# A change to a kernel

A Trainium2 kernel in raw Bass. Each change is traced through the code before it is run; then its result is given, and at the end why.

## The kernel

This version passes the check below. Parts that the changes do not touch are left out, as marked.

~~~python
from contextlib import ExitStack
import numpy as np
import concourse.bass as bass
from concourse import mybir
P = 128
OWN = P - 1
D = 256
H = 4
C = D // H
KD = D // P
BATCH = 31
ROWS = 32
VALS = D + H
BIG = float(2.0 ** 100)
LEAKY = 0.2
NORM_EPS = 1e-12
LN_EPS = 1e-5
SUM_EPS = 1e-16
F32 = mybir.dt.float32
BF16 = mybir.dt.bfloat16
I32 = mybir.dt.int32
ALU = mybir.AluOpType
ACT = mybir.ActivationFunctionType
class Shapes:
    def __init__(self, nodes, edges, attrs):
        self.nodes, self.edges, self.attrs = nodes, edges, attrs
        self.tiles = -(-edges // OWN)
        self.blocks = -(-nodes // P)
        self.rows = self.blocks * P
        self.cols = self.tiles * OWN + 1
        self.ka = -(-attrs // 32) * 16
        self.front, self.behind = self.rows - 2, self.rows - 1
        assert nodes <= self.rows - 2
class Lane:
    def __init__(self, sem):
        self.sem, self.count, self.program, self.seen = sem, 0, [], {}
    def _add(self, build, after, sem, step):
        waits = []
        for mark in after:
            if mark is not None and self.seen.get(id(mark[0]), 0) < mark[1]:
                self.seen[id(mark[0])] = mark[1]
                waits.append(mark)
        self.program.append((waits, build, sem, step))
    def do(self, build, after=()):
        self._add(build, after, self.sem, 1)
        self.count += 1
        return self.sem, self.count
    def dma(self, build, slot, after=()):
        self._add(build, after, slot.sem, 16)
        slot.count += 16
        return slot.sem, slot.count
    def hold(self, after):
        self._add(None, after, None, 0)
    def play(self, eng):
        for waits, build, sem, step in self.program:
            for s, value in waits:
                eng.wait_ge(s, value)
            if build is not None:
                build(eng).then_inc(sem, step)
class Slot:
    def __init__(self, sem):
        self.sem, self.count = sem, 0
class Phase:
    def __init__(self, nc, name):
        self.nc, self.name, self.stack = nc, name, ExitStack()
    def __enter__(self):
        self.stack.__enter__()
        self.pe, self.dve, self.act, self.pool, self.sp = (
            Lane(self.sem(n)) for n in ("pe", "dve", "act", "pool", "sp"))
        return self
    def sb(self, name, shape, dtype=F32):
        return self.stack.enter_context(self.nc.sbuf_tensor(f"{self.name}_{name}", shape, dtype))
    def psum(self, name):
        return self.stack.enter_context(self.nc.psum_tensor(f"{self.name}_{name}", [P, 512], F32))
    def sem(self, name):
        return self.stack.enter_context(self.nc.semaphore(f"{self.name}_{name}_done"))
    def slots(self, name, n):
        return [Slot(self.sem(f"{name}{i}")) for i in range(n)]
    def __exit__(self, kind, *rest):
        if kind is None:
            with self.nc.Block() as block:
                for start, lane in ((block.tensor, self.pe), (block.vector, self.dve), (block.scalar, self.act),
                                    (block.gpsimd, self.pool), (block.sync, self.sp)):
                    start(lane.play)
        return self.stack.__exit__(kind, *rest)
def rows_of(table, index):
    return dict(in_=table, in_offset=bass.IndirectOffsetOnAxis(ap=index, axis=0))
def constants(nc, keep, t, s):
    k = {}
    def sb(name, shape, dtype=F32):
        k[name] = keep.enter_context(nc.sbuf_tensor(name, shape, dtype))
        return k[name]
    ident = sb("ident", [P, P])
    slot_of = sb("slot_of", [P, P])
    upto = sb("upto", [P, P])
    run_end = sb("run_end", [P, s.tiles])
    src = sb("src_sb", [P, s.tiles], I32)
    dst = sb("dst_sb", [P, s.tiles], I32)
    weight = sb("weight_sb", [P, s.tiles])
    last_row = sb("last_row", [P, s.blocks], I32)
    has_edge = sb("has_edge", [P, s.blocks])
    groups = -(-s.tiles // P)
    with Phase(nc, "setup") as ph:
        pe, dve, pool, sp = ph.pe, ph.dve, ph.pool, ph.sp
        load = ph.slots("load", 5)
        got_src = sp.dma(lambda e: e.dma_start(src[:], t["src_cols"]), load[0])
        got_dst = sp.dma(lambda e: e.dma_start(dst[:], t["dst_cols"]), load[0])
        got_w = sp.dma(lambda e: e.dma_start(weight[:], t["weight_cols"]), load[0])
        z = pool.do(lambda e: e.memset(ident[:], 0.0))
        m_id = pool.do(lambda e: e.affine_select(
            out=ident[:], in_=ident[:], compare_op=ALU.not_equal, fill=1.0, base=0,
            pattern=[[-1, P]], channel_multiplier=1), [z])
        iota = ph.sb("iota", [P, P])
        m_io = pool.do(lambda e: e.iota(iota[:], pattern=[[1, P]], base=0, channel_multiplier=0,
                                        allow_small_or_imprecise_dtypes=True))
        a = pool.do(lambda e: e.iota(slot_of[:], pattern=[[1, P]], base=0, channel_multiplier=0,
                                     allow_small_or_imprecise_dtypes=True))
        a = pool.do(lambda e: e.memset(slot_of[:, 0:1], float(P - 1)), [a])
        b = pool.do(lambda e: e.memset(upto[:], 1.0))
        b = pool.do(lambda e: e.affine_select(
            out=upto[:], in_=upto[:], compare_op=ALU.is_ge, fill=0.0, base=0,
            pattern=[[1, P]], channel_multiplier=-1), [b])
        b = pool.do(lambda e: e.memset(upto[:, 0:1], 1.0), [b])
        d_int = [ph.sb(f"d_int{i}", [P, P], I32) for i in range(2)]
        d_f = [ph.sb(f"d_f{i}", [P, P]) for i in range(2)]
        same = [ph.sb(f"same{i}", [P, P]) for i in range(2)]
        ends = [ph.sb(f"ends{i}", [P, P]) for i in range(2)]
        turned = ph.psum("turned")
        zero = [dve.do(lambda e, x=x: e.memset(x[:], 0.0)) for x in same + ends]
        same_m = zero[:2]
        copied = [None, None]
        pe_read = [zero[2], zero[3]]
        for g in range(groups):
            n, u = min(P, s.tiles - g * P), g % 2
            m = sp.dma(lambda e, g=g, n=n, u=u: e.dma_start(d_int[u][0:n, :], t["dst_rows"][g * P:g * P + n, :]),
                       load[1 + u], [copied[u]])
            m = copied[u] = dve.do(lambda e, n=n, u=u: e.tensor_copy(d_f[u][0:n, :], d_int[u][0:n, :]), [m, same_m[u]])
            m = same_m[u] = dve.do(lambda e, n=n, u=u: e.tensor_tensor(
                same[u][0:n, 0:P - 1], d_f[u][0:n, 1:P], d_f[u][0:n, 0:P - 1], ALU.is_equal), [m, same_m[u]])
            m = dve.do(lambda e, n=n, u=u: e.tensor_tensor_scan(
                ends[u][0:n, ::-1], same[u][0:n, ::-1], iota[0:n, ::-1], 0.0, ALU.mult, ALU.max),
                [m, m_io, pe_read[u]])
            m = pe_read[u] = pe.do(lambda e, n=n, u=u: e.transpose(
                turned[:, u * P:u * P + n], ends[u][0:n, :], ident[0:n, 0:n]), [m, m_id])
            dve.do(lambda e, g=g, n=n, u=u: e.tensor_copy(
                run_end[:, g * P:g * P + n], turned[:, u * P:u * P + n]), [m])
            pe_read[u] = (dve.sem, dve.count)
        sp.hold([got_src, got_dst, got_w])
    return k
def single_rows(nc, keep, t, s):
    batches = -(-s.tiles // BATCH)
    singles = keep.enter_context(nc.sbuf_tensor("singles", [1, batches, H * ROWS + 1], F32))
    with Phase(nc, "single") as ph:
        dve, sp = ph.dve, ph.sp
        ends = ph.sb("ends", [1, 2, s.tiles], I32)
        endf = ph.sb("endf", [1, 2, s.tiles])
        pen = ph.sb("pen", [1, s.tiles])
        load = ph.slots("load", 1)[0]
        sp.dma(lambda e: e.dma_start(ends[:, 0, :], t["dst_cols"][0:1, :]), load)
        m = sp.dma(lambda e: e.dma_start(ends[:, 1, :], t["dst_cols"][P - 1:P, :]), load)
        z = dve.do(lambda e: e.memset(singles[:], -BIG))
        m = dve.do(lambda e: e.tensor_copy(endf[:], ends[:]), [m])
        m = dve.do(lambda e: e.tensor_tensor(pen[:], endf[:, 0, :], endf[:, 1, :], ALU.not_equal), [m])
        m = dve.do(lambda e: e.tensor_scalar(pen[:], pen[:], -BIG, None, ALU.mult), [m])
        for j in range(batches):
            n = min(BATCH, s.tiles - j * BATCH)
            for h in range(H):
                dve.do(lambda e, j=j, n=n, h=h: e.tensor_copy(
                    singles[:, j, ROWS * h + 1:ROWS * h + 1 + n], pen[:, j * BATCH:j * BATCH + n]), [m, z])
    return singles
class RunSums:
    GROUP = 4
    RING = 4
    def __init__(self, ph, k, s, width, table):
        self.ph, self.k, self.s, self.width, self.table = ph, k, s, width, table
        self.mask = ph.sb("run_mask", [P, self.RING, P])
        self.vals = ph.sb("vals", [P, self.RING, width])
        self.out = [ph.psum("sum0"), ph.psum("sum1")]
        self.rows = ph.sb("sum_rows", [P, 2, self.GROUP, width])
        self.stores = ph.slots("store", 2)
        self.product, self.evac, self.stored = {}, {}, {}
        self.view = table.rearrange("(t p) c -> p t c", p=P)
    def make_mask(self, i):
        k, u = self.k, i % self.RING
        return self.ph.dve.do(lambda e: e.scalar_tensor_tensor(
            self.mask[:, u, :], k["slot_of"][:], k["run_end"][:, i:i + 1], k["upto"][:], ALU.is_le, ALU.mult),
            [self.product.get(i - self.RING)])
    def carry(self, i, after, scale=None):
        act, dve, v = self.ph.act, self.ph.dve, self.vals
        w, u = self.width, i % self.RING
        if i == 0:
            return dve.do(lambda e: e.memset(v[0:1, u, :], 0.0), after)
        prev = self.out[(i - 1) % 2]
        m = act.do(lambda e: e.activation(v[0:1, u, :], prev[0:1, 0:w], ACT.Copy), after + [self.product[i - 1]])
        if scale is None:
            return m
        row = v[0:1, u, 0:D].rearrange("p (h c) -> p h c", h=H)
        m = dve.do(lambda e: e.tensor_tensor(row, row, scale.unsqueeze(2).to_broadcast([1, H, C]), ALU.mult), [m])
        return dve.do(lambda e: e.tensor_tensor(v[0:1, u, D:w], v[0:1, u, D:w], scale, ALU.mult), [m])
    def sum(self, i, after):
        ph, w, u = self.ph, self.width, i % self.RING
        out = self.out[i % 2]
        self.product[i] = ph.pe.do(lambda e: e.matmul(
            out[:, 0:w], self.mask[:, u, :], self.vals[:, u, :], start=True, stop=True),
            after + [self.evac.get(i - 2)])
    def keep(self, i):
        ph, w, grp, out = self.ph, self.width, self.GROUP, self.out[i % 2]
        g, q = i // grp, i % grp
        self.evac[i] = ph.act.do(lambda e: e.activation(
            self.rows[:, g % 2, q, :], out[:, 0:w], ACT.Copy), [self.product[i], self.stored.get(g - 2)])
        if q == grp - 1 or i == self.s.tiles - 1:
            self.stored[g] = ph.sp.dma(lambda e: e.dma_start(
                self.view[:, g * grp:g * grp + q + 1, :], self.rows[:, g % 2, 0:q + 1, :]),
                self.stores[g % 2], [self.evac[i]])
    def finish(self):
        self.ph.sp.hold([(x.sem, x.count) for x in self.stores])
def edge_pass_weighted(nc, k, t, s, table):
    with Phase(nc, "e0") as ph:
        pe, dve, act, pool, sp = ph.pe, ph.dve, ph.act, ph.pool, ph.sp
        NX = 6
        x = ph.sb("x", [P, NX, D])
        got = ph.slots("x", NX)
        sums = RunSums(ph, k, s, D, table)
        ident = k["ident"]
        load = ph.slots("load", 1)[0]
        num = ph.sb("num", [P, s.tiles], I32)
        part = ph.sb("part", [P, s.tiles], I32)
        hi = ph.sb("hi", [P, s.tiles])
        lo = ph.sb("lo", [P, s.tiles])
        iota = ph.sb("iota", [P, P], BF16)
        one_hi = ph.sb("one_hi", [P, 2, s.blocks], BF16)
        one_lo = ph.sb("one_lo", [P, 2, P], BF16)
        count = ph.psum("count")
        m = sp.dma(lambda e: e.dma_start(num[:], t["dst_next_cols"]), load)
        m1 = dve.do(lambda e: e.tensor_scalar(part[:], num[:], P.bit_length() - 1, None, ALU.arith_shift_right), [m])
        m_hi = dve.do(lambda e: e.tensor_copy(hi[:], part[:]), [m1])
        m2 = dve.do(lambda e: e.tensor_scalar(part[:], num[:], P - 1, None, ALU.bitwise_and), [m_hi])
        m_lo = dve.do(lambda e: e.tensor_copy(lo[:], part[:]), [m2])
        m_io = pool.do(lambda e: e.iota(iota[:], pattern=[[1, P]], base=0, channel_multiplier=0,
                                        allow_small_or_imprecise_dtypes=True))
        counted = {}
        weighted, carried = {}, {}
        mask = {}
        R = sums.RING
        for i in range(s.tiles + 2):
            if i < s.tiles:
                u = i % NX
                m_x = pool.dma(lambda e, i=i, u=u: e.indirect_dma_start(
                    out=x[:, u, :], out_offset=None, **rows_of(t["x_rows"], k["src_sb"][:, i:i + 1])),
                    got[u], [weighted.get(i - NX)])
                mask[i] = sums.make_mask(i)
                m = dve.do(lambda e, i=i: e.tensor_scalar(one_lo[:, i % 2, :], iota[:], lo[:, i:i + 1], None, ALU.is_equal),
                           [m_lo, m_io, counted.get(i - 2)])
                m = dve.do(lambda e, i=i: e.tensor_scalar(one_hi[:, i % 2, :], iota[:, 0:s.blocks], hi[:, i:i + 1], None,
                                                          ALU.is_equal), [m_hi, counted.get(i - 2)])
                counted[i] = pe.do(lambda e, i=i: e.matmul(
                    count[0:s.blocks, 0:P], one_hi[:, i % 2, :], one_lo[:, i % 2, :],
                    start=(i == 0), stop=(i == s.tiles - 1)), [m])
                weighted[i] = dve.do(lambda e, i=i, u=u: e.tensor_scalar(
                    sums.vals[:, i % R, :], x[:, u, :], k["weight_sb"][:, i:i + 1], None, ALU.mult),
                    [m_x, sums.product.get(i - R)])
            if 0 <= i - 1 < s.tiles:
                c = sums.carry(i - 1, [weighted[i - 1]])
                sums.sum(i - 1, [mask[i - 1], c])
            if 0 <= i - 2:
                sums.keep(i - 2)
        sums.finish()
        B = s.blocks
        cnt = ph.sb("cnt", [B, P])
        run = ph.sb("run", [B, P])
        before = ph.sb("before", [B, B])
        has = ph.sb("has", [B, P])
        base = ph.sb("base", [B, 1])
        small = ph.psum("small")
        m_b = pool.do(lambda e: e.memset(before[:], 1.0))
        m_b = pool.do(lambda e: e.affine_select(
            out=before[:], in_=before[:], compare_op=ALU.is_ge, fill=0.0, base=-1,
            pattern=[[1, B]], channel_multiplier=-1), [m_b])
        m = dve.do(lambda e: e.tensor_copy(cnt[:], count[0:B, 0:P]), [counted[s.tiles - 1]])
        m_has = dve.do(lambda e: e.tensor_scalar(has[:], cnt[:], 0.0, None, ALU.is_gt), [m])
        m = dve.do(lambda e: e.tensor_tensor_scan(run[:], cnt[:], cnt[:], 0.0, ALU.add, ALU.bypass), [m])
        m2 = pe.do(lambda e: e.matmul(small[0:B, 0:1], before[:], run[:, P - 1:P], start=True, stop=True), [m, m_b])
        m2 = dve.do(lambda e: e.tensor_copy(base[:], small[0:B, 0:1]), [m2])
        m = dve.do(lambda e: e.tensor_scalar(run[:], run[:], base[:, 0:1], -1.0, ALU.add, ALU.add), [m, m2])
        m = dve.do(lambda e: e.tensor_scalar(run[:], run[:], 0.0, None, ALU.max), [m])
        m = pe.do(lambda e: e.transpose(small[:, 128:128 + B], run[:], ident[0:B, 0:B]), [m, m2])
        m_has = pe.do(lambda e: e.transpose(small[:, 256:256 + B], has[:], ident[0:B, 0:B]), [m_has])
        dve.do(lambda e: e.tensor_copy(k["last_row"][:], small[:, 128:128 + B]), [m_has])
        dve.do(lambda e: e.tensor_copy(k["has_edge"][:], small[:, 256:256 + B]), [m_has])
def edge_pass_attention(nc, name, k, t, s, w_edge, kv_rows, q_rows, singles, table):
    CH = 8
    STEPS = 14
    LAG = BATCH + STEPS
    NV, NKV, NQ, NE = LAG + 4, 6, 6, 3
    ident = k["ident"]
    batches = -(-s.tiles // BATCH)
    T = s.tiles
    with Phase(nc, name) as ph:
        pe, dve, act, pool, sp = ph.pe, ph.dve, ph.act, ph.pool, ph.sp
        sums = RunSums(ph, k, s, VALS, table)
        we = ph.sb("we", [s.ka, 2, D])
        ea = ph.sb("ea", [s.ka, NE, 2, CH * OWN + 1])
        kv = ph.sb("kv", [P, NKV, 2, D])
        q = ph.sb("q", [P, NQ, D])
        kj = ph.sb("kj", [P, 2, D])
        vj = ph.sb("vj", [P, NV, D])
        logit = ph.sb("logit", [P, 2, H, ROWS])
        ex = ph.sb("ex", [P, 2, H, ROWS])
        pe_e = [ph.psum("e0"), ph.psum("e1")]
        flat, back, small = ph.psum("flat"), ph.psum("back"), ph.psum("small")
        d_int = ph.sb("d_int", [P, 2, P], I32)
        d_f = ph.sb("d_f", [P, P])
        pen = ph.sb("pen", [P, 2, P + 1])
        lr = ph.sb("lr", [P, 2, P])
        fw = ph.sb("fw", [P, P])
        mx = ph.sb("mx", [P, P])
        ends = ph.sb("ends", [P, 2])
        RW = H * ROWS
# ... lines 319 to 322 left out
        old = ph.sb("old", [1, H])
        scale = ph.sb("scale", [1, 2, H])
        got_kv, got_q, got_ea, got_d = (ph.slots(n, c) for n, c in (("kv", NKV), ("q", NQ), ("ea", NE), ("d", 2)))
        w_slot = ph.slots("w", 1)[0]
        got_w = sp.dma(lambda e: e.dma_start(we[:], w_edge), w_slot)
        z0 = dve.do(lambda e: e.memset(logit[:], 0.0))
        z1 = dve.do(lambda e: e.memset(pen[:], 0.0))
        z2 = dve.do(lambda e: e.memset(row_f[:], -BIG))
# ... lines 331 to 334 left out
        kj_read, v_written, v_read, dots = {}, {}, {}, {}
        turned, ex_ready, scaled = {}, {}, {}
        st = {}
        pen_read, lr_read, ex_read = {}, {}, {}
        def load_attrs(c):
            n = min(CH, T - c * CH) * OWN + 1
            ea_mark[c] = sp.dma(lambda e: e.dma_start(
                ea[:, c % NE, :, 0:n], t["attr_cols"][:, :, c * CH * OWN:c * CH * OWN + n]),
                got_ea[c % NE], [ea_read.get(c - NE)])
        def gather(i):
            u, w = i % NKV, i % NQ
            st["kv", i] = pool.dma(lambda e: e.indirect_dma_start(
                out=kv[:, u, :, :].rearrange("p a d -> p (a d)"), out_offset=None,
                **rows_of(kv_rows, k["src_sb"][:, i:i + 1])), got_kv[u], [v_written.get(i - NKV), kj_read.get(i - NKV)])
            st["q", i] = pool.dma(lambda e: e.indirect_dma_start(
                out=q[:, w, :], out_offset=None, **rows_of(q_rows, k["dst_sb"][:, i:i + 1])),
                got_q[w], [dots.get(i - NQ)])
        edge_done = {}
        def edge_product(i):
            c, off = i // CH, (i % CH) * OWN
            for a in range(2):
                m = pe.do(lambda e, a=a: e.matmul(
                    pe_e[i % 2][:, 0:D], ea[:, c % NE, a, off:off + P], we[:, a, :], start=(a == 0), stop=(a == 1)),
                    [ea_mark[c], got_w, v_written.get(i - 2), kj_read.get(i - 2)])
            ea_read[c] = edge_done[i] = m
        def logits(i):
            m, j, r = edge_done[i], i // BATCH, i % BATCH + 1
            mk = kj_read[i] = dve.do(lambda e: e.tensor_tensor(
                kj[:, i % 2, :], kv[:, i % NKV, 0, :], pe_e[i % 2][:, 0:D], ALU.add), [st["kv", i], m, dots.get(i - 2)])
            v_written[i] = dve.do(lambda e: e.tensor_tensor(
                vj[:, i % NV, :], kv[:, i % NKV, 1, :], pe_e[i % 2][:, 0:D], ALU.add), [v_read.get(i - NV)])
            for h in range(H):
                hs = slice(h * C, h * C + C)
                m = dve.do(lambda e, h=h, hs=hs: e.tensor_tensor_reduce(
                    kj[:, i % 2, hs], kj[:, i % 2, hs], q[:, i % NQ, hs], 1.0, 0.0, ALU.mult, ALU.add,
                    logit[:, j % 2, h, r:r + 1]), [mk, st["q", i], z0, turned.get(j - 2)])
            dots[i] = m
        def penalties(j):
            n = min(BATCH, T - j * BATCH)
            for h in range(H):
                m = sp.dma(lambda e, h=h: e.dma_start(
                    d_int[ROWS * h + 1:ROWS * h + 1 + n, j % 2, :], t["dst_rows"][j * BATCH:j * BATCH + n, :]),
                    got_d[j % 2], [st.get(("d", j - 2)), st["dz"]])
            m = st["d", j] = dve.do(lambda e: e.tensor_copy(d_f[:], d_int[:, j % 2, :]), [m, st.get(("ne", j - 1))])
            m = st["ne", j] = dve.do(lambda e: e.tensor_tensor(
                pen[:, j % 2, 1:P], d_f[:, 1:P], d_f[:, 0:P - 1], ALU.not_equal), [m, z1, pen_read.get(j - 2)])
            st["pen", j] = dve.do(lambda e: e.tensor_scalar(
                pen[:, j % 2, 1:P], pen[:, j % 2, 1:P], -BIG, None, ALU.mult), [m])
        st["dz"] = dve.do(lambda e: e.memset(d_int[:], 0))
        def forward(out, data, j, initial, after):
            return dve.do(lambda e: e.tensor_tensor_scan(
                out[:], pen[:, j % 2, 0:P], data, initial, ALU.add, ALU.max), after)
        def backward(out, data, j, initial, after):
            return dve.do(lambda e: e.tensor_tensor_scan(
                out[:, ::-1], pen[:, j % 2, 1:P + 1][:, ::-1], data[:, ::-1], initial, ALU.add, ALU.max), after)
        def setup_step(j, step):
            n = min(BATCH, T - j * BATCH)
            last = j * BATCH + n - 1
            lrj = lr[:, j % 2, :]
            if step == 0:
                m = turned[j] = pe.do(lambda e: e.transpose(
                    flat[:, 0:P], logit[:, j % 2, :, :].rearrange("p h r -> p (h r)"), ident[:]),
                    [dots[last], st.get("lr")])
                st["lr"] = act.do(lambda e: e.activation(
                    lrj, flat[:, 0:P], ACT.Copy, scale=1.0 / float(np.sqrt(C))), [m, lr_read.get(j - 2)])
            elif step == 1:
                m = forward(fw, lrj, j, -BIG, [st["lr"], st["pen", j], st.get("mx")])
                st["mx0"] = backward(mx, fw[:], j, -BIG, [m, st.get("exd"), st.get("edge_rows")])
            elif step == 2:
                m = pe.do(lambda e: e.transpose(small[0:1, 0:RW], mx[:, P - 1:P], ident[:]), [st["mx0"], st.get("small")])
                st["firsts"] = pe.do(lambda e: e.transpose(small[0:1, RW:2 * RW], mx[:, 0:1], ident[:]), [m])
            elif step == 3:
                both = []
                z = [z2, dve.do(lambda e: e.memset(row_b[:], -BIG), [st.get("outs")])]
                for row, at in ((row_f, 0), (row_b, RW)):
                    both.append(dve.do(lambda e, row=row, at=at: e.tensor_copy(
                        row[:, 1:1 + RW].rearrange("p (h r) -> p h r", h=H)[:, :, 1:1 + n],
                        small[0:1, at:at + RW].rearrange("p (h r) -> p h r", h=H)[:, :, 1:1 + n]),
                        [st["firsts"], st.get("outs"), st.get("old"), *z]))
                both.append(dve.do(lambda e: e.tensor_tensor_scan(
                    out_f[:, 1:1 + RW], singles[:, j, 0:RW], row_f[:, 1:1 + RW], -BIG, ALU.add, ALU.max),
                    [*both, z3, st.get("across")]))
                st["outs"] = dve.do(lambda e: e.tensor_tensor_scan(
                    out_b[:, 1:2 + RW][:, ::-1], singles[:, j, :][:, ::-1], row_b[:, 1:2 + RW][:, ::-1], -BIG,
                    ALU.add, ALU.max), [*both, z4])
                st["fs"] = both[-1]
            elif step == 4:
                m = pe.do(lambda e: e.transpose(back[:, P:P + 1], out_f[0:1, 0:RW], ident[0:1, 0:1]),
                          [st["outs"], st["fs"], st.get("ends"), st.get("exc")])
                st["across"] = pe.do(lambda e: e.transpose(back[:, P + 1:P + 2], out_b[0:1, 2:2 + RW], ident[0:1, 0:1]), [m])
            elif step == 5:
                st["ends"] = dve.do(lambda e: e.tensor_copy(ends[:], back[:, P:P + 2]), [st["across"], st.get("mx")])
                m = forward(fw, lrj, j, ends[:, 0:1], [st["ends"], st["mx0"]])
                st["mx"] = pen_read[j] = backward(mx, fw[:], j, ends[:, 1:2], [m, st["firsts"]])
            elif step == 6:
                m = st["exd"] = lr_read[j] = dve.do(
                    lambda e: e.tensor_tensor(lrj, lrj, mx[:], ALU.subtract), [st["mx"]])
                lr_read[j] = st["exp"] = act.do(lambda e: e.activation(lrj, lrj, ACT.Exp), [m])
                m = pe.do(lambda e: e.transpose(small[0:1, 0:RW], mx[:, 0:1], ident[:]), [st["mx"], *[st["outs"]]])
                st["edge_rows"] = pe.do(lambda e: e.transpose(small[0:1, RW:2 * RW], mx[:, P - 1:P], ident[:]), [m])
            elif step == 7:
                m = pe.do(lambda e: e.transpose(back[:, 0:P], lrj, ident[:]), [st["exp"], st.get("exc"), st["ends"]])
                lr_read[j] = m
                st["exc"] = ex_ready[j] = act.do(lambda e: e.activation(
                    ex[:, j % 2, :, :].rearrange("p h r -> p (h r)"), back[:, 0:P], ACT.Copy), [m, ex_read.get(j - 2)])
                first = small[0:1, 0:RW].rearrange("p (h r) -> p h r", h=H)[:, :, 1]
                final = small[0:1, RW:2 * RW].rearrange("p (h r) -> p h r", h=H)[:, :, n]
                m = dve.do(lambda e: e.tensor_tensor(scale[:, j % 2, :], old[:], first, ALU.subtract),
                           [st["edge_rows"], z5, scaled.get(j - 2), st.get("old")])
                st["scale", j] = act.do(lambda e: e.activation(scale[:, j % 2, :], scale[:, j % 2, :], ACT.Exp), [m])
                m = dve.do(lambda e: e.tensor_copy(old[:], final), [m])
                st["small"] = st["old"] = dve.do(lambda e: e.tensor_copy(
                    row_f[:, 1:1 + RW].rearrange("p (h r) -> p h r", h=H)[:, :, 0], final), [m, st["fs"]])
        m_mask, m_w = {}, {}
        def weigh(i):
            j, r, u = i // BATCH, i % BATCH + 1, i % sums.RING
            ww = ex[:, j % 2, :, r]
            m_mask[i] = sums.make_mask(i)
            v_read[i] = dve.do(lambda e: e.tensor_tensor(
                sums.vals[:, u, 0:D].rearrange("p (h c) -> p h c", h=H),
                vj[:, i % NV, :].rearrange("p (h c) -> p h c", h=H),
                ww.unsqueeze(2).to_broadcast([P, H, C]), ALU.mult),
                [ex_ready[j], v_written[i], sums.product.get(i - sums.RING)])
            m_w[i] = ex_read[j] = act.do(lambda e: e.activation(
                sums.vals[:, u, D:VALS], ww, ACT.Copy), [sums.product.get(i - sums.RING), v_read[i]])
        def sum_up(i):
            j = i // BATCH
            if i % BATCH == 0 and i > 0:
                m = scaled[j] = sums.carry(i, [v_read[i], m_w[i], st["scale", j]], scale=scale[:, j % 2, :])
            else:
                m = sums.carry(i, [v_read[i], m_w[i]])
            sums.sum(i, [m_mask[i], m])
        for c in range(NE - 1):
            load_attrs(c)
        todo, begin = {}, 0
        for j in range(batches):
            begin = max(min(T, (j + 1) * BATCH), begin + 8)
            for step in range(8):
                todo.setdefault(begin + step, []).append((j, step))
        AHEAD = 4
        for i in range(AHEAD):
            gather(i)
        edge_product(0)
        for i in range(T + LAG + 2):
            if i < T:
                if i % CH == 0 and i // CH + NE - 1 < -(-T // CH):
                    load_attrs(i // CH + NE - 1)
                if i % BATCH == 0:
                    penalties(i // BATCH)
                if i + AHEAD < T:
                    gather(i + AHEAD)
                if i + 1 < T:
                    edge_product(i + 1)
                logits(i)
            for j, step in todo.get(i, ()):
                setup_step(j, step)
            if 0 <= i - LAG < T:
                weigh(i - LAG)
            if 0 <= i - LAG - 1 < T:
                sum_up(i - LAG - 1)
            if 0 <= i - LAG - 2:
                sums.keep(i - LAG - 2)
        sums.finish()
class NodeTools:
    def __init__(self, ph, k):
        self.ph, self.k = ph, k
        self.stats = ph.sb("stats", [P, 2, 6])
        self.mv = ph.sb("mv", [P, 2, 2])
        self.rs = ph.sb("rs", [P, 2])
        self.eps = ph.sb("eps", [P, 1])
        self.eps_ok = ph.dve.do(lambda e: e.memset(self.eps[:], LN_EPS))
        self.read = {}
    def layernorm(self, b, out, x, after):
        dve, act, u = self.ph.dve, self.ph.act, b % 2
        m = dve.do(lambda e: e.bn_stats(self.stats[:, u, :], x), [*after, self.read.get(b - 2)])
        m1 = dve.do(lambda e: e.bn_aggr(self.mv[:, u, :], self.stats[:, u, :]), [m])
        m = act.do(lambda e: e.activation(self.rs[:, u:u + 1], self.mv[:, u, 1:2], ACT.Sqrt, bias=self.eps[:, 0:1]),
                   [m1, self.eps_ok])
        m = dve.do(lambda e: e.reciprocal(self.rs[:, u:u + 1], self.rs[:, u:u + 1]), [m])
        self.read[b] = dve.do(lambda e: e.tensor_scalar(
            out, x, self.mv[:, u, 0:1], self.rs[:, u:u + 1], ALU.subtract, ALU.mult), [m, m1])
        return self.read[b]
class Turn:
    def __init__(self, ph, k, name):
        self.ph, self.k = ph, k
        self.psum = ph.psum(f"{name}_turn")
        self.cols = ph.sb(f"{name}_cols", [P, 2, KD, P])
        self.copied, self.used = {}, {}
    def __call__(self, b, x, after):
        ph, u = self.ph, b % 2
        for a in range(KD):
            m = ph.pe.do(lambda e, a=a: e.transpose(
                self.psum[:, a * P:(a + 1) * P], x[:, a * P:(a + 1) * P], self.k["ident"][:]),
                [*after, self.copied.get(b - 1)])
        self.copied[b] = ph.act.do(lambda e: e.activation(
            self.cols[:, u, :, :].rearrange("p a n -> p (a n)"), self.psum[:, 0:KD * P], ACT.Copy),
            [m, self.used.get(b - 2)])
        return self.copied[b]
class Project:
    def __init__(self, ph, k, s, t, conv, turn, tables):
        self.ph, self.turn, self.tables = ph, turn, tables
        self.w = ph.sb("w_proj", [P, KD, 4 * D])
        self.bias = ph.sb("b_proj", [P, 4 * D])
        self.psum = [ph.psum("proj0"), ph.psum("proj1")]
        self.rows = ph.sb("proj_rows", [P, 2, 4 * D])
        self.stores = ph.slots("proj", 2)
        load = ph.slots("proj_w", 1)[0]
        ph.sp.dma(lambda e: e.dma_start(self.w[:], t[f"w_proj{conv}"]), load)
        self.got = ph.sp.dma(lambda e: e.dma_start(self.bias[:], t[f"b_proj{conv}"].to_broadcast([P, 4 * D])), load)
        self.added, self.stored = {}, {}
    def __call__(self, b, cols_ready):
        ph, u = self.ph, b % 2
        kv, qs = self.tables
        for half in range(2):
# ... lines 549 to 560 left out
        self.stored[b] = ph.sp.dma(lambda e: e.dma_start(qs[1][r, :], self.rows[:, u, 3 * D:4 * D]), self.stores[u])
    def finish(self):
        self.ph.sp.hold([(x.sem, x.count) for x in self.stores])
def gather_sums(ph, k, s, width, table, n=3):
    buf = ph.sb("agg", [P, n, width])
    slots = ph.slots("agg", n)
    marks, read = {}, {}
    def fetch(b):
        if b < s.blocks:
            marks[b] = ph.pool.dma(lambda e: e.indirect_dma_start(
                out=buf[:, b % n, :], out_offset=None, **rows_of(table, k["last_row"][:, b:b + 1])),
                slots[b % n], [read.get(b - n)])
    return buf, marks, read, fetch
def node_pass_resnorm(nc, k, t, s, sums_table, x1_table, tables):
    with Phase(nc, "n0") as ph:
# ... lines 576 to 580 left out
        NX = 4
# ... lines 582 to 596 left out
        m_w = sp.dma(lambda e: e.dma_start(bias[:, 1, :], t["b2"].to_broadcast([P, D])), load_w)
        m_bias = dve.do(lambda e: e.tensor_tensor(bias[:, 0, :], bias[:, 0, :], bias[:, 1, :], ALU.add), [m_w])
        got_x, stores = ph.slots("x", NX), ph.slots("x1", 3)
        x_mark, x_read, lin_read, lin_done, x1_done, x1_stored, o_read = {}, {}, {}, {}, {}, {}, {}
        def load(b):
            if b < s.blocks:
                u = b % NX
                sp.dma(lambda e: e.dma_start(x[:, u, :], t["x_rows"][b * P:(b + 1) * P, :]), got_x[u],
                       [x_read.get(b - NX), lin_done.get(b - NX)])
                x_mark[b] = sp.dma(lambda e: e.dma_start(xt[:, u, :, :], t["x_cols"][:, :, b * P:(b + 1) * P]), got_x[u])
                fetch(b)
        def first(b):
            u, v = b % 2, b % 3
            m = dve.do(lambda e: e.tensor_scalar(nb[:, u, :], agg[:, v, :], k["has_edge"][:, b:b + 1], None, ALU.mult),
# ... lines 611 to 621 left out
            lin_done[b] = turn_y.used[b] = m
        def second(b):
            u, v = b % 2, b % 3
            m = lin_read[b] = dve.do(lambda e: e.tensor_tensor(o[:, u, :], lin[u][:, 0:D], bias[:, 0, :], ALU.add),
# ... lines 626 to 653 left out
    rows = ph.sb("rows", [P, 2, D])
    marks, read, used = {}, {}, {}
    def load(b):
        if b < s.blocks:
            fetch(b)
            marks[b] = ph.sp.dma(lambda e: e.dma_start(skip[:, b % 3, :], skip_table[b * P:(b + 1) * P, :]),
                                 got[b % 3], [read.get(b - 3)])
    def rows_ready(b):
        dve, u, v = ph.dve, b % 2, b % 3
        m = dve.do(lambda e: e.tensor_scalar(rec[:, u, :], agg[:, v, D:VALS], SUM_EPS, None, ALU.add), [agg_got[b]])
        m = dve.do(lambda e: e.reciprocal(rec[:, u, :], rec[:, u, :]), [m])
        m = dve.do(lambda e: e.tensor_scalar(rec[:, u, :], rec[:, u, :], k["has_edge"][:, b:b + 1], None, ALU.mult), [m])
        m = agg_read[b] = dve.do(lambda e: e.tensor_tensor(
            rows[:, u, :].rearrange("p (h c) -> p h c", h=H), agg[:, v, 0:D].rearrange("p (h c) -> p h c", h=H),
            rec[:, u, :].unsqueeze(2).to_broadcast([P, H, C]), ALU.mult), [m, used.get(b - 2)])
        m = read[b] = dve.do(lambda e: e.tensor_tensor(rows[:, u, :], rows[:, u, :], skip[:, v, :], ALU.add), [m, marks[b]])
        return m
# ... lines 671 to 673 left out
        load, rows, rows_ready, used = conv_rows(ph, k, s, sums_table, skip_table)
# ... lines 675 to 692 left out
        load, rows, rows_ready, used = conv_rows(ph, k, s, sums_table, skip_table)
        x1 = ph.sb("x1", [P, 3, D])
        y = ph.sb("y", [P, 2, D])
        got, stores = ph.slots("x1", 3), ph.slots("out", 2)
        marks, read, stored = {}, {}, {}
        def load_all(b):
            load(b)
            if b < s.blocks:
                marks[b] = ph.sp.dma(lambda e: e.dma_start(x1[:, b % 3, :], x1_table[b * P:(b + 1) * P, :]),
                                     got[b % 3], [read.get(b - 3)])
# ... lines 703 to 713 left out
        ph.sp.hold([(x.sem, x.count) for x in stores])
def build(nc, t, s, out):
    def scratch(name, shape):
        return nc.dram_tensor(name, shape, F32, kind="Internal").ap()
    slots = s.tiles * P
    sums0 = scratch("sums0", [slots, D])
    sums = [scratch(f"sums{c}", [slots, VALS]) for c in (1, 2)]
# ... lines 721 to 733 left out
def lay_out(x, src, dst, edge_attr_194, edge_weight, L0_gnn_W1, L0_gnn_b1, L0_gnn_W2, L0_gnn_b2, **conv):
    n, e, f = x.shape[0], src.shape[0], edge_attr_194.shape[1]
    s = Shapes(n, e, f)
    def slots(a, front, behind):
        line = np.full(s.cols, behind, a.dtype)
        line[0], line[1:1 + e] = front, a
        return np.ascontiguousarray(line[np.arange(s.tiles)[:, None] * OWN + np.arange(P)[None, :]])
    def halves(w, rows):
        full = np.zeros((rows * -(-w.shape[0] // rows), w.shape[1]), w.dtype)
        full[:w.shape[0]] = w
        return np.ascontiguousarray(full.reshape(-1, rows, w.shape[1]).transpose(1, 0, 2))
# ... lines 745 to 769 left out
def kernel(**inputs):
    import concourse.bacc as _bacc
    from concourse.bass_utils import run_bass_kernel_spmd as _run
    s, arrays = lay_out(**{name: np.asarray(a) for name, a in inputs.items()})
    nc = _bacc.Bacc("TRN2", target_bir_lowering=False, num_devices=1)
    t = {name: nc.dram_tensor(name, a.shape, mybir.dt.from_np(a.dtype), kind="ExternalInput").ap()
         for name, a in arrays.items()}
    out = nc.dram_tensor("out", (s.nodes, D), F32, kind="ExternalOutput").ap()
    build(nc, t, s, out)
    r = _run(nc, [arrays], core_ids=[0])
    return r.results[0]["out"]
~~~

## The check

Each version is built for the chip and then run in the instruction-level simulator with its race detector on. The run must end, and the outputs must be finite and agree with the reference within bounds. A version can fail by a data race, a semaphore race, a deadlock, NaN or inf, wrong values, a read of memory that it has not written, or a refusal by the build. The simulator fills memory that was never written with NaN and refuses most reads of bytes that still belong to an earlier tile.

## Change 1, to the kernel above

~~~diff
--- before.py
+++ after.py
@@ -8,7 +8,7 @@
 H = 4
 C = D // H
 KD = D // P
-BATCH = 31
+BATCH = 30
 ROWS = 32
 VALS = D + H
 BIG = float(2.0 ** 100)
@@ -30,7 +30,7 @@
         self.cols = self.tiles * OWN + 1
         self.ka = -(-attrs // 32) * 16
         self.front, self.behind = self.rows - 2, self.rows - 1
-        assert nodes <= self.rows - 2
+        assert nodes <= self.rows - 2 and BATCH % 2 == 0 and BATCH < ROWS
 class Lane:
     def __init__(self, sem):
         self.sem, self.count, self.program, self.seen = sem, 0, [], {}
@@ -93,7 +93,9 @@
     ident = sb("ident", [P, P])
     slot_of = sb("slot_of", [P, P])
     upto = sb("upto", [P, P])
+    upto_open = sb("upto_open", [P, P])
     run_end = sb("run_end", [P, s.tiles])
+    link_end = sb("link_end", [P, s.tiles])
     src = sb("src_sb", [P, s.tiles], I32)
     dst = sb("dst_sb", [P, s.tiles], I32)
     weight = sb("weight_sb", [P, s.tiles])
@@ -121,6 +123,12 @@
             out=upto[:], in_=upto[:], compare_op=ALU.is_ge, fill=0.0, base=0,
             pattern=[[1, P]], channel_multiplier=-1), [b])
         b = pool.do(lambda e: e.memset(upto[:, 0:1], 1.0), [b])
+        c = pool.do(lambda e: e.memset(upto_open[:], 1.0))
+        c = pool.do(lambda e: e.affine_select(
+            out=upto_open[:], in_=upto_open[:], compare_op=ALU.is_ge, fill=0.0, base=0,
+            pattern=[[1, P]], channel_multiplier=-1), [c])
+        c = pool.do(lambda e: e.memset(upto_open[:, 0:1], 1.0), [c])
+        c = pool.do(lambda e: e.memset(upto_open[0:1, :], 0.0), [c])
         d_int = [ph.sb(f"d_int{i}", [P, P], I32) for i in range(2)]
         d_f = [ph.sb(f"d_f{i}", [P, P]) for i in range(2)]
         same = [ph.sb(f"same{i}", [P, P]) for i in range(2)]
@@ -145,6 +153,19 @@
             dve.do(lambda e, g=g, n=n, u=u: e.tensor_copy(
                 run_end[:, g * P:g * P + n], turned[:, u * P:u * P + n]), [m])
             pe_read[u] = (dve.sem, dve.count)
+        goes_on = ph.sb("goes_on", [P, s.tiles])
+        spread = ph.psum("spread")
+        ends_ready = (dve.sem, dve.count)
+        z = dve.do(lambda e: e.memset(link_end[:], -1.0))
+        m1 = dve.do(lambda e: e.tensor_scalar(goes_on[:], run_end[:], float(P - 1), None, ALU.is_equal), [ends_ready])
+        m = None
+        for a in range(1, s.tiles, 512):
+            n = min(512, s.tiles - a)
+            m = pe.do(lambda e, a=a, n=n: e.matmul(spread[:, 0:n], upto[0:1, :], run_end[0:1, a:a + n],
+                                                   start=True, stop=True), [ends_ready, b, m])
+            m = dve.do(lambda e, a=a, n=n: e.scalar_tensor_tensor(
+                link_end[:, a:a + n], spread[:, 0:n], 1.0, goes_on[:, a - 1:a - 1 + n], ALU.add, ALU.mult), [m, z, m1])
+        dve.do(lambda e: e.tensor_scalar(link_end[:, 1:], link_end[:, 1:], -1.0, None, ALU.add), [m])
         sp.hold([got_src, got_dst, got_w])
     return k
 def single_rows(nc, keep, t, s):
@@ -170,48 +191,68 @@
     return singles
 class RunSums:
     GROUP = 4
-    RING = 4
+    PAIRS = 3
+    RING = 2 * PAIRS
     def __init__(self, ph, k, s, width, table):
         self.ph, self.k, self.s, self.width, self.table = ph, k, s, width, table
         self.mask = ph.sb("run_mask", [P, self.RING, P])
+        self.link = ph.sb("link_mask", [P, self.PAIRS, P])
         self.vals = ph.sb("vals", [P, self.RING, width])
-        self.out = [ph.psum("sum0"), ph.psum("sum1")]
+        self.out = [[ph.psum(f"sum{u}{half}") for half in range(2)] for u in range(2)]
         self.rows = ph.sb("sum_rows", [P, 2, self.GROUP, width])
         self.stores = ph.slots("store", 2)
-        self.product, self.evac, self.stored = {}, {}, {}
+        self.summed = {}
+        self.used = {}
+        self.evac, self.stored = {}, {}
         self.view = table.rearrange("(t p) c -> p t c", p=P)
-    def make_mask(self, i):
-        k, u = self.k, i % self.RING
-        return self.ph.dve.do(lambda e: e.scalar_tensor_tensor(
-            self.mask[:, u, :], k["slot_of"][:], k["run_end"][:, i:i + 1], k["upto"][:], ALU.is_le, ALU.mult),
-            [self.product.get(i - self.RING)])
-    def carry(self, i, after, scale=None):
+    def free(self, i):
+        return self.used.get(i // 2 - self.PAIRS)
+    def make_masks(self, i):
+        k, u, dve = self.k, i % self.RING, self.ph.dve
+        upto = k["upto"] if i % 2 == 0 else k["upto_open"]
+        m = dve.do(lambda e: e.scalar_tensor_tensor(
+            self.mask[:, u, :], k["slot_of"][:], k["run_end"][:, i:i + 1], upto[:], ALU.is_le, ALU.mult),
+            [self.free(i)])
+        if i % 2 == 0:
+            return m
+        return dve.do(lambda e: e.tensor_scalar(
+            self.link[:, i // 2 % self.PAIRS, :], k["slot_of"][:], k["link_end"][:, i:i + 1], None, ALU.is_le))
+    def carry(self, p, after, scale=None):
         act, dve, v = self.ph.act, self.ph.dve, self.vals
-        w, u = self.width, i % self.RING
-        if i == 0:
+        w, u = self.width, 2 * p % self.RING
+        if p == 0:
             return dve.do(lambda e: e.memset(v[0:1, u, :], 0.0), after)
-        prev = self.out[(i - 1) % 2]
-        m = act.do(lambda e: e.activation(v[0:1, u, :], prev[0:1, 0:w], ACT.Copy), after + [self.product[i - 1]])
+        prev = self.out[(p - 1) % 2][1]
+        m = act.do(lambda e: e.activation(v[0:1, u, :], prev[0:1, 0:w], ACT.Copy), after + [self.summed[2 * p - 1]])
         if scale is None:
             return m
         row = v[0:1, u, 0:D].rearrange("p (h c) -> p h c", h=H)
         m = dve.do(lambda e: e.tensor_tensor(row, row, scale.unsqueeze(2).to_broadcast([1, H, C]), ALU.mult), [m])
         return dve.do(lambda e: e.tensor_tensor(v[0:1, u, D:w], v[0:1, u, D:w], scale, ALU.mult), [m])
-    def sum(self, i, after):
-        ph, w, u = self.ph, self.width, i % self.RING
-        out = self.out[i % 2]
-        self.product[i] = ph.pe.do(lambda e: e.matmul(
-            out[:, 0:w], self.mask[:, u, :], self.vals[:, u, :], start=True, stop=True),
-            after + [self.evac.get(i - 2)])
+    def sum_first(self, p, after):
+        i, out, w, u = 2 * p + 1, self.out[p % 2][1], self.width, (2 * p + 1) % self.RING
+        if i < self.s.tiles:
+            self.ph.pe.do(lambda e: e.matmul(
+                out[:, 0:w], self.mask[:, u, :], self.vals[:, u, :], start=True, stop=False),
+                after + [self.evac.get(i - 4)])
+    def sum_rest(self, p, after):
+        pe, w, u = self.ph.pe, self.width, 2 * p % self.RING
+        first, second = self.out[p % 2]
+        if 2 * p + 1 < self.s.tiles:
+            self.summed[2 * p + 1] = pe.do(lambda e: e.matmul(
+                second[:, 0:w], self.link[:, p % self.PAIRS, :], self.vals[:, u, :], start=False, stop=True), after)
+        self.summed[2 * p] = self.used[p] = pe.do(lambda e: e.matmul(
+            first[:, 0:w], self.mask[:, u, :], self.vals[:, u, :], start=True, stop=True),
+            after + [self.evac.get(2 * p - 4)])
     def keep(self, i):
-        ph, w, grp, out = self.ph, self.width, self.GROUP, self.out[i % 2]
+        ph, w, grp, out = self.ph, self.width, self.GROUP, self.out[i // 2 % 2][i % 2]
         g, q = i // grp, i % grp
         self.evac[i] = ph.act.do(lambda e: e.activation(
-            self.rows[:, g % 2, q, :], out[:, 0:w], ACT.Copy), [self.product[i], self.stored.get(g - 2)])
+            self.rows[:, g % 2, q, :], out[:, 0:w], ACT.Copy), [self.summed[i], self.stored.get(g - 2)])
         if q == grp - 1 or i == self.s.tiles - 1:
             self.stored[g] = ph.sp.dma(lambda e: e.dma_start(
                 self.view[:, g * grp:g * grp + q + 1, :], self.rows[:, g % 2, 0:q + 1, :]),
-                self.stores[g % 2], [self.evac[i]])
+                self.stores[g % 2], [self.evac[i], (ph.act.sem, ph.act.count)])
     def finish(self):
         self.ph.sp.hold([(x.sem, x.count) for x in self.stores])
 def edge_pass_weighted(nc, k, t, s, table):
@@ -228,8 +269,8 @@
         hi = ph.sb("hi", [P, s.tiles])
         lo = ph.sb("lo", [P, s.tiles])
         iota = ph.sb("iota", [P, P], BF16)
-        one_hi = ph.sb("one_hi", [P, 2, s.blocks], BF16)
-        one_lo = ph.sb("one_lo", [P, 2, P], BF16)
+        one_hi = ph.sb("one_hi", [P, 4, s.blocks], BF16)
+        one_lo = ph.sb("one_lo", [P, 4, P], BF16)
         count = ph.psum("count")
         m = sp.dma(lambda e: e.dma_start(num[:], t["dst_next_cols"]), load)
         m1 = dve.do(lambda e: e.tensor_scalar(part[:], num[:], P.bit_length() - 1, None, ALU.arith_shift_right), [m])
@@ -239,31 +280,41 @@
         m_io = pool.do(lambda e: e.iota(iota[:], pattern=[[1, P]], base=0, channel_multiplier=0,
                                         allow_small_or_imprecise_dtypes=True))
         counted = {}
-        weighted, carried = {}, {}
-        mask = {}
+        weighted, carried, mask, hot = {}, {}, {}, {}
         R = sums.RING
-        for i in range(s.tiles + 2):
+        for i in range(s.tiles + 4):
             if i < s.tiles:
                 u = i % NX
                 m_x = pool.dma(lambda e, i=i, u=u: e.indirect_dma_start(
                     out=x[:, u, :], out_offset=None, **rows_of(t["x_rows"], k["src_sb"][:, i:i + 1])),
                     got[u], [weighted.get(i - NX)])
-                mask[i] = sums.make_mask(i)
-                m = dve.do(lambda e, i=i: e.tensor_scalar(one_lo[:, i % 2, :], iota[:], lo[:, i:i + 1], None, ALU.is_equal),
-                           [m_lo, m_io, counted.get(i - 2)])
-                m = dve.do(lambda e, i=i: e.tensor_scalar(one_hi[:, i % 2, :], iota[:, 0:s.blocks], hi[:, i:i + 1], None,
-                                                          ALU.is_equal), [m_hi, counted.get(i - 2)])
-                counted[i] = pe.do(lambda e, i=i: e.matmul(
-                    count[0:s.blocks, 0:P], one_hi[:, i % 2, :], one_lo[:, i % 2, :],
-                    start=(i == 0), stop=(i == s.tiles - 1)), [m])
-                weighted[i] = dve.do(lambda e, i=i, u=u: e.tensor_scalar(
-                    sums.vals[:, i % R, :], x[:, u, :], k["weight_sb"][:, i:i + 1], None, ALU.mult),
-                    [m_x, sums.product.get(i - R)])
-            if 0 <= i - 1 < s.tiles:
-                c = sums.carry(i - 1, [weighted[i - 1]])
-                sums.sum(i - 1, [mask[i - 1], c])
-            if 0 <= i - 2:
-                sums.keep(i - 2)
+                mask[i] = sums.make_masks(i)
+                m = dve.do(lambda e, i=i: e.tensor_scalar(one_lo[:, i % 4, :], iota[:], lo[:, i:i + 1], None, ALU.is_equal),
+                           [m_lo, m_io, counted.get(i - 4)])
+                hot[i] = dve.do(lambda e, i=i: e.tensor_scalar(one_hi[:, i % 4, :], iota[:, 0:s.blocks], hi[:, i:i + 1],
+                                                               None, ALU.is_equal), [m_hi, counted.get(i - 4)])
+            p = (i - 3) // 2
+            if i >= 3 and i % 2 == 1 and 2 * p < s.tiles:
+                if p:
+                    carried[p] = sums.carry(p, [weighted[2 * p]])
+            if i < s.tiles:
+                weighted[i] = act.do(lambda e, i=i, u=u: e.activation(
+                    sums.vals[:, i % R, :], x[:, u, :], ACT.Copy, scale=k["weight_sb"][:, i:i + 1]), [m_x, sums.free(i)])
+            if i >= 3 and i % 2 == 1 and 2 * p < s.tiles:
+                if not p:
+                    carried[p] = sums.carry(p, [weighted[0]])
+                rest = [weighted.get(2 * p + 1), mask.get(2 * p + 1), mask[2 * p], carried[p]]
+                sums.sum_first(p, rest[:2])
+                sums.sum_rest(p, rest)
+                for n in range(2 * p, min(2 * p + 2, s.tiles)):
+                    counted[n] = pe.do(lambda e, n=n: e.matmul(
+                        count[0:s.blocks, 0:P], one_hi[:, n % 4, :], one_lo[:, n % 4, :],
+                        start=(n == 0), stop=(n == s.tiles - 1)), [hot[n]])
+                for n in (2 * p - 1, 2 * p - 2):
+                    if n >= 0:
+                        sums.keep(n)
+        for n in range(2 * p, s.tiles):
+            sums.keep(n)
         sums.finish()
         B = s.blocks
         cnt = ph.sb("cnt", [B, P])
@@ -291,7 +342,7 @@
     CH = 8
     STEPS = 14
     LAG = BATCH + STEPS
-    NV, NKV, NQ, NE = LAG + 4, 6, 6, 3
+    NV, NKV, NQ, NE = LAG + 4, 8, 8, 3
     ident = k["ident"]
     batches = -(-s.tiles // BATCH)
     T = s.tiles
@@ -307,7 +358,8 @@
         logit = ph.sb("logit", [P, 2, H, ROWS])
         ex = ph.sb("ex", [P, 2, H, ROWS])
         pe_e = [ph.psum("e0"), ph.psum("e1")]
-        flat, back, small = ph.psum("flat"), ph.psum("back"), ph.psum("small")
+        back, small = ph.psum("back"), ph.psum("small")
+        flat = small[:, 2 * H * ROWS:2 * H * ROWS + P]
         d_int = ph.sb("d_int", [P, 2, P], I32)
         d_f = ph.sb("d_f", [P, P])
         pen = ph.sb("pen", [P, 2, P + 1])
@@ -393,10 +445,10 @@
             lrj = lr[:, j % 2, :]
             if step == 0:
                 m = turned[j] = pe.do(lambda e: e.transpose(
-                    flat[:, 0:P], logit[:, j % 2, :, :].rearrange("p h r -> p (h r)"), ident[:]),
-                    [dots[last], st.get("lr")])
+                    flat, logit[:, j % 2, :, :].rearrange("p h r -> p (h r)"), ident[:]),
+                    [dots[last], st.get("lr"), st.get("small")])
                 st["lr"] = act.do(lambda e: e.activation(
-                    lrj, flat[:, 0:P], ACT.Copy, scale=1.0 / float(np.sqrt(C))), [m, lr_read.get(j - 2)])
+                    lrj, flat, ACT.Copy, scale=1.0 / float(np.sqrt(C))), [m, lr_read.get(j - 2)])
             elif step == 1:
                 m = forward(fw, lrj, j, -BIG, [st["lr"], st["pen", j], st.get("mx")])
                 st["mx0"] = backward(mx, fw[:], j, -BIG, [m, st.get("exd"), st.get("edge_rows")])
@@ -449,21 +501,25 @@
         def weigh(i):
             j, r, u = i // BATCH, i % BATCH + 1, i % sums.RING
             ww = ex[:, j % 2, :, r]
-            m_mask[i] = sums.make_mask(i)
+            m_mask[i] = sums.make_masks(i)
             v_read[i] = dve.do(lambda e: e.tensor_tensor(
                 sums.vals[:, u, 0:D].rearrange("p (h c) -> p h c", h=H),
                 vj[:, i % NV, :].rearrange("p (h c) -> p h c", h=H),
-                ww.unsqueeze(2).to_broadcast([P, H, C]), ALU.mult),
-                [ex_ready[j], v_written[i], sums.product.get(i - sums.RING)])
+                ww.unsqueeze(2).to_broadcast([P, H, C]), ALU.mult), [ex_ready[j], v_written[i], sums.free(i)])
             m_w[i] = ex_read[j] = act.do(lambda e: e.activation(
-                sums.vals[:, u, D:VALS], ww, ACT.Copy), [sums.product.get(i - sums.RING), v_read[i]])
-        def sum_up(i):
-            j = i // BATCH
+                sums.vals[:, u, D:VALS], ww, ACT.Copy), [sums.free(i), v_read[i]])
+        def sum_up(p):
+            i, j = 2 * p, 2 * p // BATCH
+            both = [m[n] for m in (v_read, m_w, m_mask) for n in (i + 1, i) if n in m]
+            sums.sum_first(p, both)
             if i % BATCH == 0 and i > 0:
-                m = scaled[j] = sums.carry(i, [v_read[i], m_w[i], st["scale", j]], scale=scale[:, j % 2, :])
+                m = scaled[j] = sums.carry(p, [v_read[i], m_w[i], st["scale", j]], scale=scale[:, j % 2, :])
             else:
-                m = sums.carry(i, [v_read[i], m_w[i]])
-            sums.sum(i, [m_mask[i], m])
+                m = sums.carry(p, [v_read[i], m_w[i]])
+            sums.sum_rest(p, [*both, m])
+            for n in (i - 1, i - 2):
+                if n >= 0:
+                    sums.keep(n)
         for c in range(NE - 1):
             load_attrs(c)
         todo, begin = {}, 0
@@ -471,7 +527,7 @@
             begin = max(min(T, (j + 1) * BATCH), begin + 8)
             for step in range(8):
                 todo.setdefault(begin + step, []).append((j, step))
-        AHEAD = 4
+        AHEAD = 5
         for i in range(AHEAD):
             gather(i)
         edge_product(0)
@@ -490,10 +546,10 @@
                 setup_step(j, step)
             if 0 <= i - LAG < T:
                 weigh(i - LAG)
-            if 0 <= i - LAG - 1 < T:
-                sum_up(i - LAG - 1)
-            if 0 <= i - LAG - 2:
-                sums.keep(i - LAG - 2)
+            if i - LAG >= 1 and (i - LAG) % 2 == 1 and i - LAG - 1 < T:
+                sum_up((i - LAG - 1) // 2)
+        for n in range((T - 1) // 2 * 2, T):
+            sums.keep(n)
         sums.finish()
 class NodeTools:
     def __init__(self, ph, k):
~~~

### Trace

1. The diff, in order.
   - `BATCH` goes 31 to 30, with a new assert.
   - `constants` adds `upto_open`, `link_end`, `goes_on` and a PSUM tensor `spread`.
   - `RunSums` works on pairs. `RING` is 6, `link` has 3 slots, and `out` has four PSUM tensors. `product` becomes `summed`/`used`, `sum` is split into `sum_first`/`sum_rest`, and the `keep` store gains an `act` mark.
   - `edge_pass_weighted`: one-hot slots go 2 to 4, weighting moves to ACT, and the loop and tail are new.
   - `edge_pass_attention`: `NKV`, `NQ` are 8 and `AHEAD` is 5. `flat` is columns 256..383 of `small`. `weigh`, `sum_up`, the keep calls and the tail are new.

2. PSUM space. Attention holds four `sum` tensors, `e0`, `e1`, `back` and `small`, so 8 banks of 2 KiB, exactly full. The weighted pass holds four plus `count` and `small`, 6. Setup holds `turned` and `spread`, 2. Everything fits.

3. SBUF in attention. Growth is `kv` 4 KiB, `q` 2 KiB, `vals` about 2 KiB, `run_mask` 1 KiB, `link` 1.5 KiB and 0.5 KiB of `upto_open`, plus `link_end`. `vj` falls from 49 to 48 slots. The large buffers (`ea` 24 KiB, `vj` 48, `kv` 16, `q` 8, `sum_rows` 8) add up to well below 208 KiB. No concern here.

4. Is `link_end` right and ordered? The matmul spreads `run_end[0, a..]` through row 0 of `upto`, which is all ones, and waits `ends_ready`, `b` and the previous DVE read of `spread`. The DVE op takes one PSUM input and one SBUF input and waits `m, z, m1`. It gives (end+1)·goes_on, and the final op subtracts 1, so a run that does not continue gets -1. Column 0 is -1 from the memset. `goes_on[:, a-1]` is the previous tile's flag. The final op waits the last write. Values up to 128 are exact in fp32. Sound.

5. Is the pair algebra right? The odd tile's row 0 duplicates slot 127 of the even tile, and `upto_open` zeroes it. The link mask gives every even-tile row whose run reaches 127 to slots m with `slot_of[m] <= link_end`. Output column 0 has slot value 127, so it receives them only if the run spans the whole tile. Carry row 0 of the even tile takes part too. Matches a carried prefix sum.

6. Ring reuse. `free(i)` is `used[i//2-3]`. In the weighted pass `used[p]` is recorded at i = 2p+3 and first needed at i = 2p+6. For i = 6 that is `used[0]`, recorded at 3. The link write has no wait of its own but follows the mask write in the same DVE lane, which waited. `used[p]` is the last matmul of the pair. In attention `used[p]` is recorded at once after `weigh(2p+1)`. Closed by these counts.

7. PSUM reuse. `sum_first(p)` waits `evac[2p-3]` and the first half waits `evac[2p-4]`; both were kept in trip p-1. The carry for p reads `out[(p-1)%2][1]` before `keep(2p-1)` on the ACT queue, and pair p+1 waits `evac[2p-1]`. The Trainium skill states ScalarE is strict FIFO, so that mark covers the carry. `start=True` on the second bank is followed by `start=False` in the same bank with no other group there.

8. One-hot slots: `counted[2p]` and `counted[2p+1]` appear at i = 2p+3, and slot reuse comes at 2p+4 and 2p+5. Present in time.

9. The keep order. Both passes run `for n in (2 * p - 1, 2 * p - 2)` (attention: `(i - 1, i - 2)`), odd tile first. Trip p = 1: `keep(1)` writes q = 1, `keep(0)` writes q = 0. Trip p = 2: `keep(3)` comes first, with g = 0, q = 3. It adds the ACT copy, say count K, then, since q == 3, the SP store of `self.rows[:, 0, 0:4, :]`. Only then does `keep(2)` add the ACT copy into `rows[:, 0, 2, :]`, count K+1.

10. Does the added mark close that? The store waits `[self.evac[i], (ph.act.sem, ph.act.count)]`. `do` returns `self.sem, self.count` after incrementing, so `evac[3]` is (act, K) and `act.count` is also K. `_add` keeps just one wait, act >= K. The copy of tile 2 is K+1. It waits on `summed[2]` and `stored.get(-2)`, which is None, and nothing makes it wait for the store of group 0. The DMA read of `rows[:, 0, 2, :]` and the ACT write of the same bytes are therefore unordered in both directions.

11. Is some other edge hiding there? SP has no further wait between K and the store. Later groups repeat the pattern: tiles 4g+3 then 4g+2, store before K+1. `stored[g-2]` concerns the older use of the buffer only. In practice the DMA starts late, so values may often be right; on an early start group 0 would read an unwritten slot. The overlap holds on every schedule where at least four tiles are kept through the loop.

12. Tail of the weighted pass. The last trip is i = T+3, so p = T//2. For T odd, `range(T-1, T)` keeps the last tile. For T even, `range(T, T)` is empty and the last pair, computed at i = T+1, is never kept, so its `sums0` rows stay unwritten. T follows from inputs whose sizes are not printed, so this fault is possible only. The attention tail `(T-1)//2*2` is right for both parities.

13. `flat` inside `small`. Step 0's transpose waits `st["small"]`, the last DVE read of step 7 in the previous batch. Step 2 writes `small` after `mx0`, which follows the ACT read through `st["lr"]`. No two engines meet in that bank.

14. Gathers: `gather(i+5)` waits `v_written[i-3]`, `kj_read[i-3]` and `dots[i-3]`, all earlier. Scale for batch j appears at 30(j+1)+7, the carry that needs it at 30j+45. No cycle shows. `build` is left out in part and is not needed.

15. Weighing. The unordered store read against the ACT copy of tile 4g+2 exists on every schedule and is met first, in the weighted pass at group 0. The even-T tail fault depends on an unknown size and acts later. Forecast: the race detector should report the `sum_rows` bytes, a data race.

Verdict before the run: it fails with a data race (chance of passing: 3 in 100).

### Result

The version failed with a data race.

~~~text
RaceCondition: Single-core race (core 0)
READ(e0_sum_rows) without proper synchronization with prior op WRITE(e0_sum_rows) which is Activation instruction #14, but this READ is only synchronized with Activation instructions through #13. The current op is SDMA packets on HWDGE queue of SP (qSPDynamicHW) engines 0,1,2,3,4,5,6,7,8,9,10,11,12,13,14,15 (#13 on engine 0).
Prior Instruction I-7897 : ACT Activation wait:S[e0_pe_done]>=8 out=[dt.float32@e0_sum_rows_set+512:[[2048, 128], [1, 256]]] in=[dt.float32@e0_sum10_set:[[512, 128], [1, 256]], 0, 1, 0] func=ActivationFunctionType.Copy  update:S[e0_act_done]++1
Current Instruction I-15155 :  SP DMACopy wait:S[e0_act_done]>=13 out=[dt.float32@sums0_set:[[256, 128], [32768, 4], [1, 256]]] in=[dt.float32@e0_sum_rows_set:[[2048, 128], [256, 4], [1, 256]]] queue=qSPDynamicHW mode=Copy oob_is_err=True cce_op=AluOpType.bypass single_packet=False ant_dge_precooked=True  update:S[e0_store0_done]+=16
~~~

## Trying a fix

Steps 9 and 10 found it: Activation #13 is `keep(3)`, #14 is `keep(2)`, and group 0's store waits `e0_act_done` >= 13. `keep` must store once every tile of its group is kept, preserving odd-first evacuation in both passes. Step 12's tail is mended too.

~~~diff
--- before.py
+++ after.py
@@ -250,7 +250,8 @@
         self.evac[i] = ph.act.do(lambda e: e.activation(
             self.rows[:, g % 2, q, :], out[:, 0:w], ACT.Copy), [self.summed[i], self.stored.get(g - 2)])
-        if q == grp - 1 or i == self.s.tiles - 1:
+        n = min(grp, self.s.tiles - g * grp)
+        if all(g * grp + r in self.evac for r in range(n)):
             self.stored[g] = ph.sp.dma(lambda e: e.dma_start(
-                self.view[:, g * grp:g * grp + q + 1, :], self.rows[:, g % 2, 0:q + 1, :]),
+                self.view[:, g * grp:g * grp + n, :], self.rows[:, g % 2, 0:n, :]),
                 self.stores[g % 2], [self.evac[i], (ph.act.sem, ph.act.count)])
     def finish(self):
@@ -314,5 +315,5 @@
                     if n >= 0:
                         sums.keep(n)
-        for n in range(2 * p, s.tiles):
+        for n in range((s.tiles - 1) // 2 * 2, s.tiles):
             sums.keep(n)
         sums.finish()
~~~

Group 0 is now stored after `keep(2)`, with wait 14, and covers four rows; a short last group covers exactly its own tiles. `stored[g]` still exists before group g+2 is kept, so buffer reuse stays ordered. The tail keeps the last pair for even counts and the last tile for odd ones. No memory is added. What remains is a fault in the attention pass that the early stop hid, such as in `flat` or the shorter batch; its waits appear complete. Chance of passing: 87 in 100.

The patched version passed the check.

The pass confirms that storing a group only once all its tiles are kept orders the read; the patched version was not run on a chip. The patch cures the fault and keeps the odd tile first, giving up no part of the change. The tail hunk was not tested alone, and the parity of `s.tiles` is not printed, so the pass does not prove that it was needed. The mark `(ph.act.sem, ph.act.count)` only repeats `self.evac[i]`, as it did before the patch, and could go.

## Why change 1 failed

The deciding rule, from the code and the message, is that a wait covers only increments counted up to its value; a mark taken before the last copy is added leaves that copy out. Before the change the tiles were kept in ascending order, so q == 3 was the last write of its group and its mark covered the rest.

On a chip the missing order is equally real. The Trainium skill gives about 0.6 µs to first byte on this queue, which may let #14 finish first, so actual harm is not settled (not run).

The trace in hindsight. The forecast of a data race was right, and steps 9 and 10 decided it.

Step 11's "In practice the DMA starts late" is a guess that the results do not test.

Step 12's second fault also recounts. For even T the loop ends with p = T/2, so `range(2 * p, s.tiles)` is empty and tiles T-2 and T-1 are never kept. The results leave open whether it would have shown, because T is not printed. The patched version does not have it: `range((s.tiles - 1) // 2 * 2, s.tiles)` handles either parity.

To carry over. When a change reverses or regroups the copies that fill a staging buffer, list the order in which they are issued. Then check that the store's waits cover every one of them: a "current count" mark covers nothing issued later.
